# A change to a kernel

A Trainium2 kernel in raw Bass. Each change is traced through the code before it is run; then its result is given, and at the end why.

## The inputs

From the reference program:

~~~python
kernel_name = 'mk_xattn_ffn_d1_seqx_r2_0ca223'
~~~

The reference program's inputs, by name, type and shape:

~~~text
x: float32 [4, 1024, 1024]
ctx_1024: float32 [4, 1024, 512]
L0_xattn_in_proj_w: float32 [1024, 512]
L0_xattn_conv_w: float32 [1024, 4]
L0_xattn_conv_b: float32 [1024]
L0_xattn_x_proj_w: float32 [64, 1024]
L0_xattn_dt_proj_w: float32 [1024, 32]
L0_xattn_dt_proj_b: float32 [1024]
L0_xattn_A_log: float32 [1024, 16]
L0_xattn_D: float32 [1024]
L0_ffn_W_base: float32 [1024, 1024]
L0_ffn_b_base: float32 [1024]
L0_ffn_W_router: float32 [8, 1024]
L0_ffn_A_w: float32 [8, 8, 1024]
L0_ffn_B_w: float32 [8, 1024, 8]
~~~

## The kernel

This version passes the check below. Parts that the changes do not touch are left out, as marked.

~~~python
import concourse.bass as bass
from concourse import mybir
from collections import namedtuple
from contextlib import ExitStack
B, L, DM, DI, DS, DR = 4, 1024, 512, 1024, 16, 32
P = 128
NE = DI // P
NK = DM // P
NC = 4
H = 512
NEX, RANK = 8, 8
NH = NEX * RANK
NT = B * L // P
NBLK = B * NE
SCALE = 16.0 / RANK
EPS = 1e-5
HUGE = 3.4028234663852886e38
FP32, BF16 = mybir.dt.float32, mybir.dt.bfloat16
ALU = mybir.AluOpType
ACT = mybir.ActivationFunctionType
LOGEXP, SILU, SOFT = "natural_log_exp_and_others", "silu_and_others", "softplus"
LATE = 9
FIRST_SPLITS = 6
FIRST_TAIL = NBLK - LATE
RING, DECAYS, STATES, PRODS, DRIVES = 4, 4, 3, 3, 2
DECAY_AT = [(n - 2) % DS for n in range(DS)]
DECAY_AT[12] = DECAY_AT[13] = 10
FRONT = [[(0, 0), (0, 1), (1, 0)], [(1, 1), (2, 0), (2, 1)], [(3, 0), (3, 1)], [(4, 0), (4, 1), (5, 0)],
         [(5, 1), (6, 0), (6, 1)], [(7, 0), (7, 1)], [], []]
def front_halves():
    table = []
    for E in range(NBLK):
        b, r = E // NE, E % NE
        table.append([((b + 1) * NE + c, h) for c, h in FRONT[r]] if b + 1 < B else [])
    return table
HALVES = front_halves()
HALF_INDEX = {u: i for i, u in enumerate(u for row in HALVES for u in row)}
SPREAD_OUT = (((2, 3, 4, 4), (5, 6, 7, 8), (9, 10, 11, 12)), (6, 10, 14), (6, 10, 15))
IN_ONE_GO = (((5,), (8,), (12,)), (7, 10, 14), (7, 10, 15))
def front_plan(E):
    return SPREAD_OUT if E < LATE and E % NE < NE - 1 else IN_ONE_GO
COMPLETE = [[U for U, h in (HALVES[E - 1][2:] if E else []) + HALVES[E][:2] if h == 1] for E in range(NBLK)]
B_ROWS = (1, 3, 6, 8, 11, 14)
ON_POOL = [tuple(n for n in B_ROWS if n != 8 or len(HALVES[E]) > 1) for E in range(NBLK)]
P_STEPS = [(E, n) for E in range(NBLK) for n in ON_POOL[E]]
D_STEPS = [(E, n) for E in range(NBLK) for n in range(DS) if n not in ON_POOL[E]]
P_INDEX = {s: i for i, s in enumerate(P_STEPS)}
D_INDEX = {s: i for i, s in enumerate(D_STEPS)}
P_BEFORE = [sum(len(ON_POOL[e]) for e in range(E)) for E in range(NBLK + 1)]
D_BEFORE = [DS * E - P_BEFORE[E] for E in range(NBLK + 1)]
SPREAD = tuple(n for n in range(DS) if n not in ON_POOL[NBLK - 1])
Places = namedtuple("Places", "turned routed gates masks sums xnT")
def after(engine, semaphore, count):
    if count <= 0:
        return
    engine.wait_ge(semaphore, count)
def half(h):
    return slice(h * H, (h + 1) * H)
def program(nc, t_in, out):
    u_d, yy_d = (nc.dram_tensor(name, (B, DI, L), FP32, kind="Internal").ap() for name in ("u_d", "yy_d"))
    bc_d = nc.dram_tensor("bc_d", (B, 2 * DS, L), FP32, kind="Internal").ap()
    x_rows, u_rows, yy_tiles, out_tiles = (
        dram.rearrange("b (k p) l -> (b k) p l", p=P) for dram in (t_in["x"], u_d, yy_d, out))
    with ExitStack() as stack:
        def sb(name, shape, dt=FP32):
            return stack.enter_context(nc.sbuf_tensor(name, shape, dt))
        def sem(name):
            return stack.enter_context(nc.semaphore(name))
# ... lines 69 to 94 left out
        x1 = sb("x1", [P, 2, DI])
        xn = sb("xn", [P, DI])
        xnT = sb("xnT", [P, NE, P])
        hl = sb("hl", [P, NH + NEX + 6])
        left = sb("left", [P, NEX + 6])
        top = sb("top", [P, 8])
        g = sb("g", [P, NH + 1])
        gT = sb("gT", [NH + 1, P])
        eps, unit, rowsum, nmean, sumsq, lnvar, rstd, nbias, egap, esum, gate1, pause = (sb(n, [P, 1]) for n in (
            "eps", "unit", "rowsum", "nmean", "sumsq", "lnvar", "rstd", "nbias", "egap", "esum", "gate1", "pause"))
        row = [stack.enter_context(nc.psum_tensor(f"row{i}", [P, L], FP32)) for i in range(2)]
        y_ps = stack.enter_context(nc.psum_tensor("y_ps", [P, L], FP32))
        bank_a = stack.enter_context(nc.psum_tensor("bank_a", [P, H], FP32))
        bank_b = stack.enter_context(nc.psum_tensor("bank_b", [P, H], FP32))
        NHX = NH + NEX
        beside = Places((bank_a, bank_a), bank_a[:, 0:NHX], bank_b[0:NH + 1, 0:P], bank_b[:, 2 * P:2 * P + 2 * NEX],
                        (bank_a, bank_a), xnT)
        alone = [Places((row[0][:, 0:H], row[0][:, H:L]), row[1][:, 0:NHX], row[1][0:NH + 1, H:H + P],
                        row[1][:, 2 * P:2 * P + 2 * NEX], (bank_a, bank_b), place)
                 for place in (xnT, conv[:, 0, :].rearrange("p (k c) -> p k c", c=P))]
        def alone_at(j):
            return alone[(j - FIRST_TAIL) % 2]
        ch_in, ident_in, w_x_in, w_bdt_in, a_in, sel_in, dense_in = (sem(n) for n in (
            "ch_in", "ident_in", "w_x_in", "w_bdt_in", "a_in", "sel_in", "dense_in"))
        ctx_in = [sem(f"ctx_in{k}") for k in range(NK)]
        w_in_in = [sem(f"w_in_in{i}") for i in range(2)]
        us_in = [sem(f"us_in{i}") for i in range(NE)]
        c_in = [sem(f"c_in{i}") for i in range(RING)]
        b_in = [sem(f"b_in{i}") for i in range(len(B_ROWS))]
        u_out = [sem(f"u_out{i}") for i in range(2)]
        res_out = [sem(f"res_out{h}") for h in range(2)]
        x_tail, yy_tail = ([sem(f"{n}{j}") for j in range(FIRST_TAIL + 1, NT)] for n in ("x_tail", "yy_tail"))
        xrow_in, bc_out, u_again_in, yy_out, x_in, yyt_in = (sem(n) for n in (
            "xrow_in", "bc_out", "u_again_in", "yy_out", "x_in", "yyt_in"))
        x0_ready, x_ready, conv_begun, conv_step, conv_done, u_ready, u_used, us_used, xd_copied = (sem(n) for n in (
            "x0_ready", "x_ready", "conv_begun", "conv_step", "conv_done", "u_ready", "u_used", "us_used", "xd_copied"))
        first_begun, first_step, first_done, conv_first = (sem(n) for n in ("first_begun", "first_step", "first_done", "conv_first"))
        split_high, split_rest, split_mid, split_rest2, split_done = (sem(n) for n in (
            "split_high", "split_rest", "split_mid", "split_rest2", "split_done"))
        first_split = sem("first_split")
        dt_ready, v_copied, delta_ready, du_ready = (sem(n) for n in ("dt_ready", "v_copied", "delta_ready", "du_ready"))
        gsum_ready, gmean_ready, gsq_ready, glnvar_ready, grstd_ready, gbias_ready, sz_ready, gate_turned, gate_copied = (
            sem(n) for n in ("gsum_ready", "gmean_ready", "gsq_ready", "glnvar_ready", "grstd_ready", "gbias_ready",
                             "sz_ready", "gate_turned", "gate_copied"))
        a_step, skip_ready, skip_used, b_ready, pool_drive, dve_drive, decay_ready, scan_done, prod_ready, summed, yy_ready = (
            sem(n) for n in ("a_step", "skip_ready", "skip_used", "b_ready", "pool_drive", "dve_drive", "decay_ready",
                             "scan_done", "prod_ready", "summed", "yy_ready"))
        consts_set, x1_ready, rowsum_ready, nmean_ready, sumsq_ready, lnvar_ready, rstd_ready, nbias_ready, xn_ready = (
            sem(n) for n in ("consts_set", "x1_ready", "rowsum_ready", "nmean_ready", "sumsq_ready", "lnvar_ready",
                             "rstd_ready", "nbias_ready", "xn_ready"))
        xn_turned, xnT_ready, ra_ready, hl_ready, top_ready, rest_masked, left_ready, egap_ready, esum_ready = (
            sem(n) for n in ("xn_turned", "xnT_ready", "ra_ready", "hl_ready", "top_ready", "rest_masked", "left_ready",
                             "egap_ready", "esum_ready"))
        gate1_ready, mask_ready, gm_ready, g_ready, g_turned, gT_ready, o_ready, res_ready = (
            sem(n) for n in ("gate1_ready", "mask_ready", "gm_ready", "g_ready", "g_turned", "gT_ready", "o_ready", "res_ready"))
        def scan_of(step):
            return step[0] * DS + step[1] + 1
        def x1_place(j):
            if j <= FIRST_TAIL:
                return x1[:, j % 2, :]
            return ctx[:, j - FIRST_TAIL - 1, :] if j <= FIRST_TAIL + NK else c_rows[:, j - FIRST_TAIL - 1 - NK, :]
        def yy_place(j):
            if j <= FIRST_TAIL:
                return xn[:, :]
            k = j - FIRST_TAIL - 1
            return b_rows[:, k, :] if k < len(B_ROWS) else drive_rows[:, k - len(B_ROWS), :]
        def front_bank(E, i):
            return bank_a if front_plan(E) is SPREAD_OUT and i != 1 else bank_b
        block = stack.enter_context(nc.Block())
        @block.sync
        def _(sp):
            def load_ctx(b, k):
                if b == 1:
                    sp.wait_ge(x0_ready, NE)
                elif b > 1:
                    sp.wait_ge(us_used, (b - 1) * 2 * NE)
                sp.dma_start(ctx[:, k, :], t_in["ctx"][b, :, k, :]).then_inc(ctx_in[k], 16)
            def load_w_in(U):
                if U >= 2:
                    if U - 2 < NE:
                        sp.wait_ge(x0_ready, U - 1)
                    else:
                        sp.wait_ge(x_ready, HALF_INDEX[U - 2, 1] + 1)
                sp.dma_start(w_in[:, U % 2, :, :], t_in["w_in"][U % NE]).then_inc(w_in_in[U % 2], 16)
            def load_xrow(E):
                after(sp, gate_turned, 2 * E)
                sp.dma_start(xrow[:, :], x_rows[E]).then_inc(xrow_in, 16)
            def store_u(U):
                sp.wait_ge(u_ready, U + 1)
                sp.dma_start(u_rows[U], decay[:, U % DECAYS, :] if U < NE else conv[:, U % 2, :]).then_inc(u_out[U % 2], 16)
            def load_us(b, s):
                if s == 0:
                    for i in range(2):
                        sp.wait_ge(u_out[i], 16 * (b + 1) * (NE // 2))
                    sp.wait_ge(x_ready, HALF_INDEX[b * NE + NE - 1, 1] + 1)
                after(sp, us_used, (b - 1) * 2 * NE + s - NE + 1)
                h, c = s // NE, s % NE
                sp.dma_start(ctx[:, c // 2, half(c % 2)], u_rows[b * NE + c][:, half(h)]).then_inc(us_in[c], 16)
            def load_u_again(E):
                sp.wait_ge(u_out[E % 2], 16 * (E // 2 + 1))
                after(sp, skip_used, E)
                sp.dma_start(skip[:, :], u_rows[E]).then_inc(u_again_in, 16)
            def store_bc(b):
                sp.wait_ge(xd_copied, 2 * b + 2)
                sp.dma_start(bc_d[b], xd[0:2 * DS, :]).then_inc(bc_out, 16)
            def load_c(q):
                if q >= NBLK * DS:
                    return
                b, n = q // (NE * DS), q % DS
                sp.wait_ge(bc_out, 16 * (b + 1))
                after(sp, prod_ready, q - RING + 1)
                sp.dma_start(c_rows[:, q % RING, :], bc_d[b, DS + n:DS + n + 1, :].to_broadcast([P, L])).then_inc(c_in[q % RING], 16)
            def load_b(b, i):
                sp.wait_ge(bc_out, 16 * (b + 1))
                last = max([0] + [P_INDEX[s] + 1 for s in P_STEPS if s[0] < b * NE and s[1] == B_ROWS[i]])
                after(sp, pool_drive, last)
                sp.dma_start(b_rows[:, i, :], bc_d[b, B_ROWS[i]:B_ROWS[i] + 1, :].to_broadcast([P, L])).then_inc(b_in[i], 16)
            def store_yy(E):
                b, e = E // NE, E % NE
                sp.wait_ge(yy_ready, E + 1)
                sp.dma_start(yy_d[b, :, e * P:(e + 1) * P].rearrange("(k p) c -> p k c", p=P),
                             yy[:, :].rearrange("p (k c) -> p k c", c=P)).then_inc(yy_out, 16)
            def load_x(j):
                if j <= FIRST_TAIL:
                    after(sp, x1_ready, 2 * j)
                    for h in range(2):
                        after(sp, res_out[h], 16 * (j - 1))
                elif j <= FIRST_TAIL + NK:
                    sp.wait_ge(us_used, (B - 1) * 2 * NE)
                else:
                    sp.wait_ge(prod_ready, NBLK * DS)
                sp.dma_start(x1_place(j), x_rows[j]).then_inc(x_in if j <= FIRST_TAIL else x_tail[j - FIRST_TAIL - 1], 16)
            def load_yy(j, stored):
                sp.wait_ge(yy_out, 16 * stored)
                if j <= FIRST_TAIL:
                    after(sp, xn_turned, 2 * j)
                else:
                    sp.wait_ge(scan_done, NBLK * DS)
                sp.dma_start(yy_place(j), yy_tiles[j]).then_inc(yyt_in if j <= FIRST_TAIL else yy_tail[j - FIRST_TAIL - 1], 16)
            def store_half(j, h):
                sp.wait_ge(res_ready, 2 * j + h + 1)
                sp.dma_start(out_tiles[j][:, half(h)], x1_place(j)[:, half(h)]).then_inc(res_out[h], 16)
            load_ctx(0, 0)
            load_w_in(0)
            for k in range(1, NK):
                load_ctx(0, k)
            sp.dma_start(ch[:, :, :], t_in["chan"]).then_inc(ch_in, 16)
            load_xrow(0)
            load_w_in(1)
            sp.dma_start(w_x[:, :, :], t_in["w_x"]).then_inc(w_x_in, 16)
            sp.dma_start(a[:, :, :], t_in["a_log"]).then_inc(a_in, 16)
            sp.dma_start(ident[:, :], t_in["ident"]).then_inc(ident_in, 16)
            sp.dma_start(w_bdt[:, :], t_in["w_bdt"]).then_inc(w_bdt_in, 16)
            sp.dma_start(sel[:, :, :], t_in["pick"]).then_inc(sel_in, 16)
            for c in range(NE):
                load_w_in(c + 2)
                store_u(c)
            for k in range(NK):
                load_ctx(1, k)
            load_u_again(0)
            store_bc(0)
            load_b(0, 0)
            load_c(0)
            load_b(0, 1)
            for i in range(1, RING - 1):
                load_c(i)
            for i in range(2, len(B_ROWS)):
                load_b(0, i)
            sp.dma_start(w_ra[:, :, :], t_in["w_ra"]).then_inc(dense_in, 16)
            sp.dma_start(w_o[:, :, :], t_in["w_o"]).then_inc(dense_in, 16)
            def section(E, m):
                b, r, j = E // NE, E % NE, E - LATE
                load_c(E * DS + m + RING - 1)
                last = r == NE - 1 and b + 1 < B
                if last:
                    if m == 4:
                        store_bc(b + 1)
                    for i, n in enumerate(B_ROWS):
                        if m == max(n + 1, 6 + i):
                            load_b(b + 1, i)
                if m == 2 and j >= 1:
                    store_half(j - 1, 1)
                if m == 3:
                    if E:
                        store_yy(E - 1)
                    if j >= -1:
                        load_x(j + 1)
                if m == 4 and j >= -1:
                    load_yy(j + 1, E if r == 0 else E - 1)
                if m == 5 and E + 1 < NBLK:
                    load_xrow(E + 1)
                if m == 7 and E + 1 < NBLK:
                    load_u_again(E + 1)
                for i, at in enumerate((7, 10, 14)):
                    if m == at and len(HALVES[E]) > i and HALVES[E][i][1] == 1 and HALVES[E][i][0] + 2 < NBLK:
                        load_w_in(HALVES[E][i][0] + 2)
                if m == 13:
                    for U in COMPLETE[E]:
                        store_u(U)
                if m == 14 and j >= 0:
                    store_half(j, 0)
                if r == NE - 2 and b + 1 < B:
                    if m == 0:
                        for s in range(NE):
                            load_us(b + 1, s)
                    if 7 <= m <= 10:
                        for s in range(NE + 2 * (m - 7), NE + 2 * (m - 7) + 2):
                            load_us(b + 1, s)
                if r == NE - 1 and m == 5 and b + 2 < B:
                    for k in range(NK):
                        load_ctx(b + 2, k)
                if E == NBLK - 1 and m == 6:
                    for j in range(FIRST_TAIL + 1, FIRST_TAIL + 1 + NK):
                        load_x(j)
            for E in range(NBLK):
                for m in range(DS):
                    section(E, m)
            store_half(FIRST_TAIL - 1, 1)
            store_yy(NBLK - 1)
            for j in range(FIRST_TAIL + 1, NT):
                load_yy(j, NBLK)
                if j > FIRST_TAIL + NK:
                    load_x(j)
# ... lines 318 to 320 left out
            for i in range(2):
                sp.wait_ge(res_out[i], 16 * NT)
                sp.wait_ge(u_out[i], 16 * NBLK // 2)
            sp.wait_ge(bc_out, 16 * B)
        @block.tensor
        def _(pe):
            freed = [None]
            freed_a = [None]
            def take_bank_a():
                if freed_a[0] is not None:
                    pe.wait_ge(*freed_a[0])
            def take_bank_b():
                if freed[0] is not None:
                    pe.wait_ge(*freed[0])
            def project(E, i, ks):
# ... lines 336 to 347 left out
                for k in ks:
                    last = nc.tensor.matmul(bank[:, :], w_in[:, U % 2, k, :], ctx[:, k, half(h)], start=(k == 0), stop=(k == NK - 1))
                if NK - 1 in ks:
                    last.then_inc(x_ready, 1)
                    (freed_a if bank is bank_a else freed)[0] = conv_done, HALF_INDEX[U, h] + 1
            def dt_half(E, h):
                take_bank_b()
                pe.wait_ge(xd_copied, 2 * (E // NE) + h + 1)
                nc.tensor.matmul(bank_b[:, :], w_bdt[96:96 + DR, E % NE * P:(E % NE + 1) * P], xd[96:96 + DR, half(h)],
                                 start=True, stop=True).then_inc(dt_ready, 1)
                freed[0] = v_copied, 2 * E + h - 1
            def turn_gate(E, h):
                take_bank_b()
                if h == 0:
                    pe.wait_ge(sz_ready, E + 1)
                for c in range(NE // 2):
                    last = nc.tensor.transpose(bank_b[:, c * P:(c + 1) * P], xrow[:, h * H + c * P:h * H + (c + 1) * P], ident[:, :])
                last.then_inc(gate_turned, 1)
                freed[0] = gate_copied, 2 * E + h + 1
            def reduce_u(b, h, cs):
                if 0 in cs:
                    take_bank_b()
                for c in cs:
                    pe.wait_ge(us_in[c], 16 * (2 * (b - 1) + h + 1))
                    last = nc.tensor.matmul(bank_b[:, :], w_x[:, c, :], ctx[:, c // 2, half(c % 2)], start=(c == 0), stop=(c == NE - 1))
                    last.then_inc(us_used, 1)
                if NE - 1 in cs:
                    freed[0] = xd_copied, 2 * b + h + 1
            def spread(E, n):
                q = E * DS + n
                if E == 0 and n == 0:
                    pe.wait_ge(first_split, FIRST_SPLITS)
                elif n == 0 and E % NE == 0:
                    pe.wait_ge(split_done, E // NE)
                after(pe, scan_done, q - 1)
                for h in range(2):
                    last = nc.tensor.matmul(row[n % 2][:, half(h)], sel[:, SPREAD.index(n), :], parts[:, E // NE % 2, half(h)], start=True, stop=True)
                last.then_inc(b_ready, 1)
            def turn_into_y(source, first, last_one):
                for i in range(NE):
                    last = nc.tensor.matmul(y_ps[:, i * P:(i + 1) * P], source[:, i * P:(i + 1) * P], ident[:, :],
                                            start=(first and i % (H // P) == 0), stop=last_one, is_transpose=True, skip_group_check=True)
                return last
            def add_skip(E):
                pe.wait_ge(skip_ready, E + 1)
                turn_into_y(skip, False, False).then_inc(skip_used, 1)
            def add_up(q):
                E, n = q // DS, q % DS
                if n == 0:
                    after(pe, yy_ready, E)
                pe.wait_ge(prod_ready, q + 1)
                turn_into_y(prod[:, q % PRODS, :], n == 0, n == DS - 1).then_inc(summed, 1)
            def turn(j, i, at, single):
                if i == 0:
                    pe.wait_ge(xn_ready, j + 1)
                if not single:
                    pe.wait_ge(xnT_ready, 2 * j - 1 + i)
                elif i == 0:
                    if j == 0:
                        take_bank_a()
# ... lines 408 to 410 left out
                for c in range(NE // 2):
                    k = (NE // 2) * i + c
                    last = nc.tensor.transpose(at.turned[i][:, c * P:(c + 1) * P], xn[:, k * P:(k + 1) * P], ident[:, :])
                last.then_inc(xn_turned, 1)
            def route(j, at):
                pe.wait_ge(xnT_ready, 2 * j + 2)
                after(pe, hl_ready, j)
                for k in range(NE):
                    last = nc.tensor.matmul(at.routed, at.xnT[:, k, :], w_ra[:, k, :], start=(k == 0), stop=(k == NE - 1))
                last.then_inc(ra_ready, 1)
            def product(j, h, ks, at, single):
                if 0 in ks and single:
                    if h == 0:
                        pe.wait_ge(hl_ready, j + 1)
                    else:
                        pe.wait_ge(res_ready, 2 * j + 1)
                elif 0 in ks:
                    pe.wait_ge(res_ready, 2 * j if j == FIRST_TAIL else 2 * j - 1 + h)
                for k in ks:
                    nc.tensor.matmul(at.sums[h][:, :], at.xnT[:, k, :], w_o[:, k, half(h)], start=(k == 0), stop=False)
            def turn_gates(j, at, single):
                pe.wait_ge(g_ready, j + 1)
                if single:
                    take_bank_b()
                nc.tensor.transpose(at.gates, g[:, :], ident[:, :]).then_inc(g_turned, 1)
                freed[0] = gT_ready, j + 1
            def experts(j, h, at):
                pe.wait_ge(gT_ready, j + 1)
                nc.tensor.matmul(at.sums[h][:, :], gT[:, :], w_bdt[0:NH + 1, half(h)], start=False, stop=True).then_inc(o_ready, 1)
            def project_first(c):
                after(pe, first_done, c - 1)
                pe.wait_ge(w_in_in[c % 2], 16 * (c // 2 + 1))
                for k in range(NK):
                    if c == 0:
                        pe.wait_ge(ctx_in[k], 16)
                    for h in range(2):
                        last = nc.tensor.matmul(row[c % 2][:, half(h)], w_in[:, c % 2, k, :], ctx[:, k, half(h)],
                                                start=(k == 0), stop=(k == NK - 1), skip_group_check=True)
                last.then_inc(x0_ready, 1)
            def reduce_first(c):
                pe.wait_ge(u_ready, c + 1)
                for h in range(2):
                    last = nc.tensor.matmul(y_ps[:, half(h)], w_x[:, c, :], decay[:, c % DECAYS, half(h)], start=(c == 0), stop=(c == NE - 1),
                                            skip_group_check=True)
                last.then_inc(u_used, 1)
# ... lines 456 to 464 left out
            for h in range(2):
                pe.wait_ge(xd_copied, h + 1)
                nc.tensor.matmul(row[0][:, half(h)], w_bdt[96:96 + DR, 0:P], xd[96:96 + DR, half(h)], start=True, stop=True).then_inc(dt_ready, 1)
            pe.wait_ge(ident_in, 16)
            pe.wait_ge(sel_in, 16)
            pe.wait_ge(delta_ready, 1)
            spread(0, 0)
            def section(E, m):
# ... lines 473 to 498 left out
                if dense:
                    if m in (6, 7, 9, 10):
                        k = 2 * (6, 7, 9, 10).index(m)
                        product(j, 0, [k, k + 1], beside, True)
                    if m == 11:
# ... lines 504 to 509 left out
                if dense:
                    if m >= 13:
                        product(j, 1, range(3 * (m - 13), min(3 * (m - 13) + 3, NE)), beside, True)
                    if m == 15:
                        experts(j, 1, beside)
# ... lines 515 to 522 left out
            add_up(NBLK * DS - 1)
            pe.wait_ge(scan_done, NBLK * DS)
            for i in range(2):
                turn(FIRST_TAIL, i, alone_at(FIRST_TAIL), False)
# ... lines 527 to 542 left out
        def _(act):
            def table(name):
                nc.scalar.preload_act_table_set(name)
            def gate_sum(E):
                act.wait_ge(xrow_in, 16 * (E + 1))
                after(act, gmean_ready, E)
                nc.scalar.activation(xrow[:, :], xrow[:, :], ACT.Copy, accum_out=gsum[:, :]).then_inc(gsum_ready, 1)
                act.wait_ge(gsum_ready, E + 1)
                after(act, gbias_ready, E)
                nc.scalar.activation(gmean[:, :], gsum[:, :], ACT.Copy, scale=-1.0 / DI).then_inc(gmean_ready, 1)
            def gate_squares(E):
                act.wait_ge(gmean_ready, E + 1)
                after(act, dve_drive, D_BEFORE[max(E - 1, 0)])
                after(act, pool_drive, P_BEFORE[max(E - 1, 0)])
                after(act, glnvar_ready, E)
                nc.scalar.activation(du[:, E % 2, :], xrow[:, :], ACT.Square, bias=gmean[:, :], accum_out=gsq[:, :]).then_inc(gsq_ready, 1)
            def gate_scale(E):
                act.wait_ge(gsq_ready, E + 1)
                after(act, grstd_ready, E)
                nc.scalar.activation(glnvar[:, :], gsq[:, :], ACT.Ln, bias=eps[:, :], scale=1.0 / DI).then_inc(glnvar_ready, 1)
                act.wait_ge(glnvar_ready, E + 1)
                after(act, sz_ready, E)
                nc.scalar.activation(grstd[:, :], glnvar[:, :], ACT.Exp, scale=-0.5).then_inc(grstd_ready, 1)
                act.wait_ge(grstd_ready, E + 1)
                nc.scalar.activation(gbias[:, :], gmean[:, :], ACT.Copy, scale=grstd[:, :]).then_inc(gbias_ready, 1)
            def gate_rows(E):
                act.wait_ge(gbias_ready, E + 1)
                nc.scalar.activation(xrow[:, :], xrow[:, :], ACT.Silu, bias=gbias[:, :], scale=grstd[:, :]).then_inc(sz_ready, 1)
            def take_gate(E, h):
                act.wait_ge(gate_turned, 2 * E + h + 1)
                after(act, yy_ready, E)
                nc.scalar.activation(gate[:, half(h)], bank_b[:, :], ACT.Copy).then_inc(gate_copied, 1)
            def take_v(E, h):
                act.wait_ge(dt_ready, 2 * E + h + 1)
                after(act, du_ready, E - 1)
                nc.scalar.activation(delta[:, E % 2, half(h)], bank_b[:, :], ACT.Identity,
                                     bias=ch[:, E % NE, NC + 1:NC + 2]).then_inc(v_copied, 1)
            def soften(E):
                if E:
                    act.wait_ge(v_copied, 2 * E)
                    nc.scalar.activation(delta[:, E % 2, :], delta[:, E % 2, :], ACT.Softplus).then_inc(delta_ready, 1)
                else:
                    act.wait_ge(dt_ready, 2)
                    nc.scalar.activation(delta[:, 0, :], row[0][:, :], ACT.Softplus, bias=ch[:, 0, NC + 1:NC + 2]).then_inc(delta_ready, 1)
            def begin_conv(E, i):
                U, h = HALVES[E][i]
                c = U % NE
                bias, tap = ch[:, c, NC:NC + 1], ch[:, c, NC - 1:NC]
                if h == 0:
                    if U >= NE + 2:
                        act.wait_ge(u_out[U % 2], 16 * (U // 2))
                    nc.scalar.activation(conv[:, U % 2, H:H + NC - 1], bias.to_broadcast([P, NC - 1]), ACT.Copy)
                act.wait_ge(x_ready, HALF_INDEX[U, h] + 1)
                new = slice(0, H) if h == 0 else slice(H + NC - 1, L)
                nc.scalar.activation(conv[:, U % 2, new], front_bank(E, i)[:, (NC - 1) * h:], ACT.Identity, bias=bias, scale=tap).then_inc(conv_begun, 1)
            def finish_u(U):
                if U >= NE:
                    act.wait_ge(conv_done, HALF_INDEX[U, 1] + 1)
                    u = conv[:, U % 2, :]
                else:
                    act.wait_ge(first_done, U + 1)
                    u = decay[:, U % DECAYS, :]
                nc.scalar.activation(u, u, ACT.Silu).then_inc(u_ready, 1)
            def take_xd(b, h):
                if b == 0:
                    act.wait_ge(u_used, NE)
                else:
                    act.wait_ge(us_used, ((b - 1) * 2 + h + 1) * NE)
                    act.wait_ge(dt_ready, 2 * NE * b)
                    act.wait_ge(bc_out, 16 * b)
                    after(act, split_rest2, b - 1)
                source = y_ps[:, half(h)] if b == 0 else bank_b[:, :]
                nc.scalar.activation(xd[:, half(h)], source, ACT.Copy).then_inc(xd_copied, 1)
            def split_first(b):
                act.wait_ge(xd_copied, 2 * b + 2)
                after(act, b_ready, D_BEFORE[(b - 1) * NE])
                nc.scalar.activation(parts[:, b % 2, :], xd[0:96, :], ACT.Copy).then_inc(split_high, 1)
            def split_second(b):
                act.wait_ge(split_rest, b)
                for p in (32, 64):
                    last = nc.scalar.activation(parts[p:p + 32, b % 2, :], xd[p:p + 32, :], ACT.Copy)
                last.then_inc(split_mid, 1)
            def split_third(b):
                act.wait_ge(split_rest2, b)
                nc.scalar.activation(parts[64:96, b % 2, :], xd[64:96, :], ACT.Copy).then_inc(split_done, 1)
            def make_decay(E, n):
                q = E * DS + n
                if n == 0:
                    act.wait_ge(delta_ready, E + 1)
                if (E, n) in P_INDEX:
                    after(act, scan_done, q - 1)
                    to = row[n % 2]
                else:
                    i = D_INDEX[E, n]
                    if i >= DECAYS:
                        act.wait_ge(scan_done, scan_of(D_STEPS[i - DECAYS]))
                    else:
                        act.wait_ge(u_out[i % 2], 16 * (NE // 2))
                    to = decay[:, i % DECAYS, :]
                nc.scalar.activation(to[:, :], delta[:, E % 2, :], ACT.Exp, scale=a[:, E % NE, n:n + 1]).then_inc(decay_ready, 1)
            def scale_skip(E):
                act.wait_ge(du_ready, E + 1)
                nc.scalar.activation(skip[:, :], skip[:, :], ACT.Copy, scale=a[:, E % NE, DS:DS + 1]).then_inc(skip_ready, 1)
            def row_sum(j):
                act.wait_ge(x1_ready, 2 * j + 2)
                after(act, xn_turned, 2 * j)
                after(act, nmean_ready, j)
                nc.scalar.activation(xn[:, :], x1_place(j), ACT.Copy, accum_out=rowsum[:, :]).then_inc(rowsum_ready, 1)
                act.wait_ge(rowsum_ready, j + 1)
                after(act, xn_ready, j)
                nc.scalar.activation(nmean[:, :], rowsum[:, :], ACT.Copy, scale=-1.0 / DI).then_inc(nmean_ready, 1)
            def squares(j):
                act.wait_ge(nmean_ready, j + 1)
                nc.scalar.activation(xn[:, :], x1_place(j), ACT.Square, bias=nmean[:, :], accum_out=sumsq[:, :]).then_inc(sumsq_ready, 1)
            def inverse_std(j):
                act.wait_ge(sumsq_ready, j + 1)
                nc.scalar.activation(lnvar[:, :], sumsq[:, :], ACT.Ln, bias=eps[:, :], scale=1.0 / DI).then_inc(lnvar_ready, 1)
                act.wait_ge(lnvar_ready, j + 1)
                nc.scalar.activation(rstd[:, :], lnvar[:, :], ACT.Exp, scale=-0.5).then_inc(rstd_ready, 1)
                act.wait_ge(rstd_ready, j + 1)
                nc.scalar.activation(nbias[:, :], nmean[:, :], ACT.Copy, scale=rstd[:, :]).then_inc(nbias_ready, 1)
            def normalise(j):
                act.wait_ge(nbias_ready, j + 1)
                nc.scalar.activation(xn[:, :], x1_place(j), ACT.Identity, bias=nbias[:, :], scale=rstd[:, :]).then_inc(xn_ready, 1)
            def take_turned(j, i, at, single):
                act.wait_ge(xn_turned, 2 * j + i + 1)
                if not single:
                    act.wait_ge(o_ready, 2 * j if j == FIRST_TAIL else 2 * j - 2)
                k = (NE // 2) * i
                nc.scalar.activation(at.xnT[:, k:k + NE // 2, :], at.turned[i][:, :], ACT.Copy).then_inc(xnT_ready, 1)
            def take_routing(j, at):
                act.wait_ge(ra_ready, j + 1)
                after(act, g_ready, j)
                nc.scalar.activation(hl[:, 0:NHX], at.routed, ACT.Copy).then_inc(hl_ready, 1)
            def exp_gap(j):
                act.wait_ge(top_ready, j + 1)
                after(act, mask_ready, j)
                nc.scalar.activation(egap[:, :], top[:, 0:1], ACT.Exp, bias=top[:, 1:2], scale=-1.0).then_inc(egap_ready, 1)
                act.wait_ge(egap_ready, j + 1)
                after(act, gate1_ready, j)
                nc.scalar.activation(esum[:, :], egap[:, :], ACT.Identity, bias=unit[:, :], scale=1.0 / SCALE).then_inc(esum_ready, 1)
            def take_gates(j, at):
                act.wait_ge(g_turned, j + 1)
                nc.scalar.activation(gT[:, :], at.gates, ACT.Copy).then_inc(gT_ready, 1)
            def begin_first(c):
                act.wait_ge(x0_ready, c + 1)
                if c >= DECAYS:
                    act.wait_ge(u_used, c - DECAYS + 1)
                    act.wait_ge(u_out[c % 2], 16 * ((c - DECAYS) // 2 + 1))
                nc.scalar.activation(decay[:, c % DECAYS, :], row[c % 2][:, :], ACT.Identity, bias=ch[:, c, NC:NC + 1],
                                     scale=ch[:, c, NC - 1:NC]).then_inc(first_begun, 1)
# ... lines 694 to 805 left out
        def _(dve):
# ... lines 807 to 810 left out
            def taps_first(c):
                dve.wait_ge(first_begun, c + 1)
                for back in range(1, NC):
                    if back > 1:
                        dve.wait_ge(first_step, c * (NC - 2) + back - 1)
                    nc.vector.scalar_tensor_tensor(decay[:, c % DECAYS, back:], row[c % 2][:, 0:L - back], ch[:, c, NC - 1 - back:NC - back],
                                                   decay[:, c % DECAYS, back:], ALU.mult, ALU.add).then_inc(first_step if back < NC - 1 else first_done, 1)
            def taps(E, i):
                U, h = HALVES[E][i]
                c, k, bank = U % NE, HALF_INDEX[U, h], front_bank(E, i)
                dve.wait_ge(conv_begun, k + 1)
                if h == 1:
                    nc.vector.scalar_tensor_tensor(conv[:, U % 2, H:H + NC - 1], bank[:, 0:NC - 1], ch[:, c, NC - 1:NC],
                                                   conv[:, U % 2, H:H + NC - 1], ALU.mult, ALU.add).then_inc(conv_first, 1)
                    dve.wait_ge(conv_first, U - NE + 1)
                for back in range(1, NC):
                    if back > 1:
                        dve.wait_ge(conv_step, k * (NC - 2) + back - 1)
                    end = min(h * H + H + back, L)
                    to = conv[:, U % 2, h * H + back:end]
                    nc.vector.scalar_tensor_tensor(to, bank[:, 0:end - h * H - back], ch[:, c, NC - 1 - back:NC - back],
                                                   to, ALU.mult, ALU.add).then_inc(conv_step if back < NC - 1 else conv_done, 1)
            def drive(E, n):
                if n == 0:
                    dve.wait_ge(du_ready, E + 1)
                dve.wait_ge(b_ready, D_INDEX[E, n] + 1)
                nc.vector.tensor_tensor(row[n % 2][:, :], du[:, E % 2, :], row[n % 2][:, :], ALU.mult).then_inc(dve_drive, 1)
            def scan(E, n):
# ... lines 839 to 848 left out
                after(dve, prod_ready, q - STATES + 1)
                nc.vector.tensor_tensor_scan(state[:, q % STATES, :], factor, term, 0.0, ALU.mult, ALU.add).then_inc(scan_done, 1)
            def gated_y(E):
                dve.wait_ge(summed, E * DS + DS)
                dve.wait_ge(gate_copied, 2 * E + 2)
                after(dve, yy_out, E * 16)
                nc.vector.tensor_tensor(yy[:, :], gate[:, :], y_ps[:, :], ALU.mult).then_inc(yy_ready, 1)
            def largest(j):
                dve.wait_ge(hl_ready, j + 1)
                after(dve, egap_ready, j)
                nc.vector.memset(pause[:, :], 0.0)
                nc.vector.max(top[:, :], hl[:, NH:NHX]).then_inc(top_ready, 1)
                dve.wait_ge(top_ready, j + 1)
                nc.vector.memset(top[:, 2:], -HUGE).then_inc(rest_masked, 1)
                dve.wait_ge(consts_set, 4)
                dve.wait_ge(rest_masked, j + 1)
                nc.vector.match_replace(left[:, :], top[:, :], hl[:, NH:], HUGE).then_inc(left_ready, 1)
            def first_gate(j):
                dve.wait_ge(esum_ready, j + 1)
                nc.vector.reciprocal(gate1[:, :], esum[:, :]).then_inc(gate1_ready, 1)
            def gates(j, at):
                dve.wait_ge(egap_ready, j + 1)
                nc.vector.tensor_scalar(at.masks[:, 0:NEX], hl[:, NH:NHX], top[:, 0:1], egap[:, :],
                                        ALU.is_equal, ALU.max).then_inc(mask_ready, 1)
                dve.wait_ge(mask_ready, j + 1)
                dve.wait_ge(left_ready, j + 1)
# ... lines 875 to 883 left out
            def add_residual(j, h, at):
                dve.wait_ge(o_ready, 2 * j + h + 1)
                x = x1_place(j)[:, half(h)]
                nc.vector.tensor_tensor(x, x, at.sums[h][:, :], ALU.add).then_inc(res_ready, 1)
            dve.wait_ge(ch_in, 16)
            for c in range(NE):
# ... lines 890 to 902 left out
            def section(E, m):
# ... lines 904 to 918 left out
                if dense and m == 10:
                    if r == NE - 2 and b + 1 < B:
                        dve.wait_ge(xd_copied, 2 * (b + 1) + 1)
                    elif len(HALVES[E]) > 1:
                        dve.wait_ge(conv_done, HALF_INDEX[HALVES[E][1]] + 1)
                    elif r == NE - 1 and b + 1 < B:
                        dve.wait_ge(v_copied, 2 * (E + 1))
                    else:
# ... lines 927 to 936 left out
            def choose(j):
                largest(j)
                first_gate(j)
                gates(j, alone_at(j))
            choose(FIRST_TAIL)
            for j in range(FIRST_TAIL, NT):
                add_residual(j, 0, alone_at(j))
                if j + 1 < NT:
                    choose(j + 1)
                add_residual(j, 1, alone_at(j))
        @block.gpsimd
        def _(pool):
            def make_du(E):
                pool.wait_ge(delta_ready, E + 1)
                pool.wait_ge(u_again_in, 16 * (E + 1))
                after(pool, dve_drive, D_BEFORE[max(E - 1, 0)])
                nc.gpsimd.tensor_tensor(du[:, E % 2, :], delta[:, E % 2, :], skip[:, :], ALU.mult).then_inc(du_ready, 1)
            def drive(E, n):
                i, k = P_INDEX[E, n], B_ROWS.index(n)
                if n == B_ROWS[0]:
                    pool.wait_ge(du_ready, E + 1)
                pool.wait_ge(b_in[k], 16 * (E // NE + 1))
                if i >= DRIVES:
                    pool.wait_ge(scan_done, scan_of(P_STEPS[i - DRIVES]))
                nc.gpsimd.tensor_tensor(drive_rows[:, i % DRIVES, :], du[:, E % 2, :], b_rows[:, k, :], ALU.mult).then_inc(pool_drive, 1)
            def product(q):
                pool.wait_ge(c_in[q % RING], 16 * (q // RING + 1))
                pool.wait_ge(scan_done, q + 1)
                after(pool, summed, q - PRODS + 1)
                nc.gpsimd.tensor_tensor(prod[:, q % PRODS, :], state[:, q % STATES, :], c_rows[:, q % RING, :], ALU.mult).then_inc(prod_ready, 1)
            def add_x(j, h):
                if h == 0 and j <= FIRST_TAIL:
                    pool.wait_ge(x_in, 16 * (j + 1))
                    pool.wait_ge(yyt_in, 16 * (j + 1))
                elif h == 0:
                    pool.wait_ge(x_tail[j - FIRST_TAIL - 1], 16)
                    pool.wait_ge(yy_tail[j - FIRST_TAIL - 1], 16)
                x = x1_place(j)[:, half(h)]
                nc.gpsimd.tensor_tensor(x, x, yy_place(j)[:, half(h)], ALU.add).then_inc(x1_ready, 1)
            def split_rest_of(b, first):
                if first:
                    pool.wait_ge(split_high, b)
                    pool.wait_ge(bc_out, 16 * (b + 1))
                else:
                    pool.wait_ge(split_mid, b)
                nc.gpsimd.tensor_tensor(xd[0:96, :], xd[0:96, :], parts[:, b % 2, :], ALU.subtract).then_inc(split_rest if first else split_rest2, 1)
            make_du(0)
            drive(0, B_ROWS[0])
            def section(E, m):
                b, r, j = E // NE, E % NE, E - LATE
                step = (E + (m + 2) // DS, (m + 2) % DS)
                if step in P_INDEX:
                    drive(*step)
                product(E * DS + m)
                if j >= -1 and m in (7, 10):
                    add_x(j + 1, (7, 10).index(m))
                if r == NE - 1 and b + 1 < B and m in (6, 8):
                    split_rest_of(b + 1, m == 6)
                if m == 12 and E + 1 < NBLK:
                    make_du(E + 1)
            for E in range(NBLK):
                for m in range(DS):
                    section(E, m)
            for j in range(FIRST_TAIL + 1, NT):
                for h in range(2):
                    add_x(j, h)
def kernel(**inputs):
    import numpy as np
    import concourse.bacc as bacc
    from concourse.bass_utils import run_bass_kernel_spmd as run
    i = {k: np.asarray(v) for k, v in inputs.items()}
    w_x = i["L0_xattn_x_proj_w"]
    bc = w_x[DR:]
    pick = np.zeros((96, len(SPREAD), P), np.float32)
    for k, n in enumerate(SPREAD):
        pick[n::32, k, :] = 1.0
    def by_partition(columns):
        return columns.reshape(NE, P, -1).transpose(1, 0, 2)
    w_bdt = np.zeros((P, DI), np.float32)
    w_bdt[0:NH] = i["L0_ffn_B_w"].transpose(0, 2, 1).reshape(NH, DI)
    w_bdt[NH] = i["L0_ffn_b_base"]
    w_bdt[96:96 + DR] = i["L0_xattn_dt_proj_w"].T
    w_in = i["L0_xattn_in_proj_w"].reshape(NE, P, NK, P)
    arrays = {
        "x": i["x"],
        "ctx": i["ctx_1024"].reshape(B, L, NK, P).transpose(0, 3, 2, 1),
        "w_in": w_in.transpose(0, 3, 2, 1),
# ... lines 1024 to 1034 left out
    for name, a in arrays.items():
        arrays[name] = a = np.ascontiguousarray(a)
        t[name] = nc.dram_tensor(f"in_{name}", a.shape, mybir.dt.from_np(a.dtype), kind="ExternalInput").ap()
    out = nc.dram_tensor("out", (B, L, DI), FP32, kind="ExternalOutput").ap()
    program(nc, t, out)
    r = run(nc, [{f"in_{name}": a for name, a in arrays.items()}], core_ids=[0])
    return r.results[0]["out"]
~~~

## The check

Each version is built for the chip and then run in the instruction-level simulator with its race detector on. The run must end, and the outputs must be finite and agree with the reference within bounds. A version can fail by a data race, a semaphore race, a deadlock, NaN or inf, wrong values, a read of memory that it has not written, or a refusal by the build. The simulator fills memory that was never written with NaN and refuses most reads of bytes that still belong to an earlier tile. The race detector takes semaphore waits and drains, with what follows from them, as order. Queue order serves between TensorE's matmuls and transposes, except in the row-tile case below; on another engine it does not order a compute instruction's write after an earlier compute instruction's read, whatever the distance. It also counts as data races, when nothing orders them, two engines on one PSUM bank and 32-partition quadrant, reads included; two matmuls from different row tiles of one tiling mode into one bank and quadrant; and two Pool instructions in which different Q7 cores both read or both write the same 16 partitions, the cores being counted from each operand's start partition. A wait on an engine's compute instruction covers its earlier compute instructions. Most reads of SBUF or PSUM bytes last written under another tensor's name are refused, padding included.

## Change 1, to the kernel above

~~~diff
--- before.py
+++ after.py
@@ -124,8 +124,8 @@
         u_out = [sem(f"u_out{i}") for i in range(2)]
         res_out = [sem(f"res_out{h}") for h in range(2)]
         x_tail, yy_tail = ([sem(f"{n}{j}") for j in range(FIRST_TAIL + 1, NT)] for n in ("x_tail", "yy_tail"))
-        xrow_in, bc_out, u_again_in, yy_out, x_in, yyt_in = (sem(n) for n in (
-            "xrow_in", "bc_out", "u_again_in", "yy_out", "x_in", "yyt_in"))
+        xrow_in, bc_out, u_again_in, yy_out, x_in = (sem(n) for n in (
+            "xrow_in", "bc_out", "u_again_in", "yy_out", "x_in"))
         x0_ready, x_ready, conv_begun, conv_step, conv_done, u_ready, u_used, us_used, xd_copied = (sem(n) for n in (
             "x0_ready", "x_ready", "conv_begun", "conv_step", "conv_done", "u_ready", "u_used", "us_used", "xd_copied"))
         first_begun, first_step, first_done, conv_first = (sem(n) for n in ("first_begun", "first_step", "first_done", "conv_first"))
@@ -153,9 +153,9 @@
             if j <= FIRST_TAIL:
                 return x1[:, j % 2, :]
             return ctx[:, j - FIRST_TAIL - 1, :] if j <= FIRST_TAIL + NK else c_rows[:, j - FIRST_TAIL - 1 - NK, :]
+        def sums_of_x1(j):
+            return 16 * min(j, FIRST_TAIL + 1) + 2 * max(0, j - FIRST_TAIL - 1)
         def yy_place(j):
-            if j <= FIRST_TAIL:
-                return xn[:, :]
             k = j - FIRST_TAIL - 1
             return b_rows[:, k, :] if k < len(B_ROWS) else drive_rows[:, k - len(B_ROWS), :]
         def front_bank(E, i):
@@ -216,7 +216,7 @@
                              yy[:, :].rearrange("p (k c) -> p k c", c=P)).then_inc(yy_out, 16)
             def load_x(j):
                 if j <= FIRST_TAIL:
-                    after(sp, x1_ready, 2 * j)
+                    after(sp, x1_ready, sums_of_x1(j))
                     for h in range(2):
                         after(sp, res_out[h], 16 * (j - 1))
                 elif j <= FIRST_TAIL + NK:
@@ -226,11 +226,8 @@
                 sp.dma_start(x1_place(j), x_rows[j]).then_inc(x_in if j <= FIRST_TAIL else x_tail[j - FIRST_TAIL - 1], 16)
             def load_yy(j, stored):
                 sp.wait_ge(yy_out, 16 * stored)
-                if j <= FIRST_TAIL:
-                    after(sp, xn_turned, 2 * j)
-                else:
-                    sp.wait_ge(scan_done, NBLK * DS)
-                sp.dma_start(yy_place(j), yy_tiles[j]).then_inc(yyt_in if j <= FIRST_TAIL else yy_tail[j - FIRST_TAIL - 1], 16)
+                sp.wait_ge(scan_done, NBLK * DS)
+                sp.dma_start(yy_place(j), yy_tiles[j]).then_inc(yy_tail[j - FIRST_TAIL - 1], 16)
             def store_half(j, h):
                 sp.wait_ge(res_ready, 2 * j + h + 1)
                 sp.dma_start(out_tiles[j][:, half(h)], x1_place(j)[:, half(h)]).then_inc(res_out[h], 16)
@@ -279,8 +276,6 @@
                         store_yy(E - 1)
                     if j >= -1:
                         load_x(j + 1)
-                if m == 4 and j >= -1:
-                    load_yy(j + 1, E if r == 0 else E - 1)
                 if m == 5 and E + 1 < NBLK:
                     load_xrow(E + 1)
                 if m == 7 and E + 1 < NBLK:
@@ -644,7 +639,7 @@
                 act.wait_ge(du_ready, E + 1)
                 nc.scalar.activation(skip[:, :], skip[:, :], ACT.Copy, scale=a[:, E % NE, DS:DS + 1]).then_inc(skip_ready, 1)
             def row_sum(j):
-                act.wait_ge(x1_ready, 2 * j + 2)
+                act.wait_ge(x1_ready, sums_of_x1(j + 1))
                 after(act, xn_turned, 2 * j)
                 after(act, nmean_ready, j)
                 nc.scalar.activation(xn[:, :], x1_place(j), ACT.Copy, accum_out=rowsum[:, :]).then_inc(rowsum_ready, 1)
@@ -965,14 +960,15 @@
                 after(pool, summed, q - PRODS + 1)
                 nc.gpsimd.tensor_tensor(prod[:, q % PRODS, :], state[:, q % STATES, :], c_rows[:, q % RING, :], ALU.mult).then_inc(prod_ready, 1)
             def add_x(j, h):
-                if h == 0 and j <= FIRST_TAIL:
-                    pool.wait_ge(x_in, 16 * (j + 1))
-                    pool.wait_ge(yyt_in, 16 * (j + 1))
-                elif h == 0:
+                if h == 0:
                     pool.wait_ge(x_tail[j - FIRST_TAIL - 1], 16)
                     pool.wait_ge(yy_tail[j - FIRST_TAIL - 1], 16)
                 x = x1_place(j)[:, half(h)]
                 nc.gpsimd.tensor_tensor(x, x, yy_place(j)[:, half(h)], ALU.add).then_inc(x1_ready, 1)
+            def add_yy(j, stored):
+                pool.wait_ge(x_in, 16 * (j + 1))
+                pool.wait_ge(yy_out, 16 * stored)
+                nc.gpsimd.dma_start(x1_place(j), yy_tiles[j], accum_op=ALU.add).then_inc(x1_ready, 16)
             def split_rest_of(b, first):
                 if first:
                     pool.wait_ge(split_high, b)
@@ -988,8 +984,8 @@
                 if step in P_INDEX:
                     drive(*step)
                 product(E * DS + m)
-                if j >= -1 and m in (7, 10):
-                    add_x(j + 1, (7, 10).index(m))
+                if j >= -1 and m == 6:
+                    add_yy(j + 1, E if r == 0 else E - 1)
                 if r == NE - 1 and b + 1 < B and m in (6, 8):
                     split_rest_of(b + 1, m == 6)
                 if m == 12 and E + 1 < NBLK:
~~~

### Trace

1. The hunks in diff order:
 - Semaphores: `yyt_in` is gone from the list.
 - New `sums_of_x1(j)`; `yy_place` loses its `xn` branch.
 - `load_x`: the `x1_ready` threshold goes from `2 * j` to `sums_of_x1(j)`.
 - `load_yy`: only the tail form is left (`scan_done`, `yy_tail`); the `xn_turned` wait goes.
 - Sync section: the call of `load_yy` at `m == 4` goes.
 - `row_sum`: the threshold is now `sums_of_x1(j + 1)`.
 - Pool: `add_x` handles the tail only; new `add_yy` adds yy from DRAM into `x1` with an accumulating DMA that raises `x1_ready` by 16.
 - Pool section: two `add_x` calls at m 7 and 10 become one `add_yy` at m 6.

2. Names. FIRST_TAIL = 32 - 9 = 23. `yy_place` is called in `load_yy` and `add_x`, and both are now reached only for j in 24..31, so k = 0..7: six `b_rows` and two `drive_rows`. `yy_tail[j - 24]` has 8 entries. No printed line still names `yyt_in`.

3. Legality of the new instruction. `nc.gpsimd.dma_start(x1_place(j), yy_tiles[j], accum_op=ALU.add)` goes from DRAM to SBUF, fp32 on both sides, [128, 1024]. The Trainium skill's DMA page allows accumulate during DMA only from GpSimd, which is the issuer here, and no cast or transpose is involved. Each destination element is named once. A row is 4 KiB, so descriptors are few. The increment is 16, a multiple of 16, as a DMA must have.

4. Which tiles. Pool section has `j >= -1 and m == 6`, j = E - 9, so E = 8 adds tile 0, E = 20 adds tile 12 and E = 31 adds tile 23. `load_x(j + 1)` at m 3 covers the same 0..23. Each tile is loaded once and added once.

5. Does the accumulate meet another access of its bytes? The same page warns that an accumulate reads and later writes its destination with nothing held in between. Before it, `pool.wait_ge(x_in, 16 * (j + 1))` covers the load of tile j. `x_in` loads are one at a time: `load_x(j)` waits for `x1_ready` at `sums_of_x1(j)` = 16j, the full count of accumulate j-1, which itself waited for load j-1. After it, `row_sum(j)` waits for 16(j+1); squares, normalise, residual and store follow from that through `nmean_ready`, `nbias_ready`, and `res_ready`. The slot j % 2 last held j-2, whose stores are covered by `res_out[h]` at 16(j-1). That chain is whole.

6. Is the DRAM source written? `yy_out` at 16 * stored, with stored E for r == 0 and E - 1 otherwise. E = 8: tile 0 needs blocks 0..7, 8 stores, threshold 128. E = 15: tile 7 needs 8, 14 are awaited. E = 16: tile 8 needs 16 and awaits 16. E = 31: tile 23 needs 24, 30 are awaited. Stores are serial, since `gated_y` waits for `yy_out` at 16E before it rewrites `yy`, so a partial count of a later store cannot stand in.

7. Does the earlier place on Pool close a cycle? Pool now blocks at m 6, after `product(E*16+6)`, instead of at m 7. At r == 0 it needs store_yy(E-1). `product(E*16+3)` already waits for `summed` at E*16+1, and `add_up(E*16)` waits for `yy_ready` E, so gated_y(E-1) is done by then. Sync reaches m 3 once `load_c(E*16+6)` sees `prod_ready` E*16+3, three products into the block. At m 2 it also needs `store_half(j-1, 1)`, thus add_residual(j-1, 1) on VectorE. With Pool stopped after product 6, `prod_ready - STATES` still lets scan 8 pass, and the drive for step 8, where it is Pool's, was issued at the start of m 6. PE's product(j, 0) starts at m 6 in `bank_a`, the bank that residual j-1 must have left, so that residual belongs earlier. Its exact place in VectorE's section is left out; the printed order leaves two scans of slack.

8. Neighbours on Pool at m 6: in r == 7 `split_rest_of(b+1, True)` follows add_yy. Sync's load_x and store_yy are at m 3, before `store_bc` at m 4, so neither needs that split. This closes.

9. The removed `xn_turned` wait protected the load into `xn`, which no longer exists. `row_sum` still has `after(act, xn_turned, 2 * j)` before it writes `xn`. `xn`'s first access is now row_sum's write, so no unwritten read arises.

10. Counts of `x1_ready`: sums_of_x1(1) = 16, (13) = 208, (24) = 384, (25) = 386, (32) = 400. The tail adds 2 per tile by `tensor_tensor`. `load_x` uses it to j = 23 only: 368. Row sums use 16..400. The counts agree with the increments.

11. Can mixed increments meet the wait for 384? Accumulate 23 is issued at E = 31, m 6, and Pool does not wait for its completion. add_x(24..31) could contribute up to 16 ones, so 368 + 16 would also reach 384 if nothing ordered them. add_x(24, 0) waits for `yy_tail[0]`, and that load waits for `scan_done` 512 and `yy_out` 512. Scan 511 needs decay (31, 15) from ScalarE, which runs in program order. If row_sum(23) stands in ScalarE's section 31 before that decay, its 384 wait is passed before `scan_done` 512, and no tail increment can serve it. If it stands after the loop, nothing printed orders the two.

12. Correction of scope for step 11: ScalarE's section is among the left-out lines 694 to 805, so the place of row_sum(23) is not visible. The printed hints favour the section: adds used to end at m 10 of the same section, PE turns tile 23 directly after `scan_done` 512, and in the ordinary blocks turn(j) had to finish near the start of section j + 9, which leaves the end of the previous section for the row sum, squares and normalise. For tail tiles 24 on, all increments are single-engine and in order.

13. Weighing. Operands, thresholds, slots, and the cycle check hold. The riskiest new access is the accumulate into `x1`, closed by `pool.wait_ge(x_in, 16 * (j + 1))` ahead of it and row_sum's wait for 16(j+1) behind it. The remaining doubt is a semaphore race on `x1_ready` at the handover from DMA to compute increments, which rests on an unseen line. The forecast is a pass, with that race as the likeliest failure.

Verdict before the run: it passes the check (chance of passing: 69 in 100).

### Result

The version failed with a semaphore race.

~~~text
SemaphoreRace: Pool (I-21367) increments semaphore 200:x1_ready from 384 to 385 and is not ordered after Activation (I-14173)'s wait for it >= 384, which can be met by Pool (I-21322) (incremented it to 384) and also by Pool (I-21322) (incremented it to 384) and this update: on hardware the wait may pass after either.
~~~

## Trying a fix

Step 11 found this handover: I-14173 is `row_sum(23)` waiting for 384, I-21322 is accumulate 23, and I-21367 is `add_x(24, 0)`, raising 384 to 385. Pool needs a wait for the accumulate's full count before its first tail add, wherever ScalarE's wait stands.

~~~diff
--- before.py
+++ after.py
@@ -994,4 +994,5 @@
                 for m in range(DS):
                     section(E, m)
+            pool.wait_ge(x1_ready, sums_of_x1(FIRST_TAIL + 1))
             for j in range(FIRST_TAIL + 1, NT):
                 for h in range(2):
~~~

An increment that a wait did not count is safe once it is ordered after those it counted. Pool's wait for 384 puts all 16 tail increments after accumulate 23. That accumulate is already issued and needs nothing later from Pool, so no cycle arises. Earlier accumulates are chained through `load_x` and `x_in`. The remaining risk is a second race, hidden so far, from the removed Sync waits. Chance of passing: 88 in 100.

The patched version stopped with an error in the simulator.

~~~text
RuntimeError: Attempt to update semaphore #200 x1_ready but it's being used by a software dma
~~~

### A second try, on top of the first

The first try ordered the handover, so its race is not what this message reports; a second fault now shows, and the patch fell short of it. Semaphore 200, `x1_ready`, is raised by `add_yy` through a DMA issued from GpSimd, 24 times 16, and then by `tensor_tensor` in `add_x`, 16 times 1. The simulator refuses such an update of a semaphore that a software DMA uses, and a wait does not alter that. The Trainium skill's DMA page likewise says to dedicate a semaphore to DMA. The change set this off by making accumulates raise `x1_ready`. The repair has to give each kind its own semaphore: accumulates keep `x1_ready`, read at 16 per tile up to 384, and tail adds take a new one, read at 2 to 16. Pool's extra wait can go.

~~~diff
--- before.py
+++ after.py
@@ -125,6 +125,6 @@
         res_out = [sem(f"res_out{h}") for h in range(2)]
         x_tail, yy_tail = ([sem(f"{n}{j}") for j in range(FIRST_TAIL + 1, NT)] for n in ("x_tail", "yy_tail"))
-        xrow_in, bc_out, u_again_in, yy_out, x_in = (sem(n) for n in (
-            "xrow_in", "bc_out", "u_again_in", "yy_out", "x_in"))
+        xrow_in, bc_out, u_again_in, yy_out, x_in, x1_tail = (sem(n) for n in (
+            "xrow_in", "bc_out", "u_again_in", "yy_out", "x_in", "x1_tail"))
         x0_ready, x_ready, conv_begun, conv_step, conv_done, u_ready, u_used, us_used, xd_copied = (sem(n) for n in (
             "x0_ready", "x_ready", "conv_begun", "conv_step", "conv_done", "u_ready", "u_used", "us_used", "xd_copied"))
@@ -154,6 +154,4 @@
                 return x1[:, j % 2, :]
             return ctx[:, j - FIRST_TAIL - 1, :] if j <= FIRST_TAIL + NK else c_rows[:, j - FIRST_TAIL - 1 - NK, :]
-        def sums_of_x1(j):
-            return 16 * min(j, FIRST_TAIL + 1) + 2 * max(0, j - FIRST_TAIL - 1)
         def yy_place(j):
             k = j - FIRST_TAIL - 1
@@ -217,5 +215,5 @@
             def load_x(j):
                 if j <= FIRST_TAIL:
-                    after(sp, x1_ready, sums_of_x1(j))
+                    after(sp, x1_ready, 16 * j)
                     for h in range(2):
                         after(sp, res_out[h], 16 * (j - 1))
@@ -640,5 +638,8 @@
                 nc.scalar.activation(skip[:, :], skip[:, :], ACT.Copy, scale=a[:, E % NE, DS:DS + 1]).then_inc(skip_ready, 1)
             def row_sum(j):
-                act.wait_ge(x1_ready, sums_of_x1(j + 1))
+                if j <= FIRST_TAIL:
+                    act.wait_ge(x1_ready, 16 * (j + 1))
+                else:
+                    act.wait_ge(x1_tail, 2 * (j - FIRST_TAIL))
                 after(act, xn_turned, 2 * j)
                 after(act, nmean_ready, j)
@@ -965,5 +966,5 @@
                     pool.wait_ge(yy_tail[j - FIRST_TAIL - 1], 16)
                 x = x1_place(j)[:, half(h)]
-                nc.gpsimd.tensor_tensor(x, x, yy_place(j)[:, half(h)], ALU.add).then_inc(x1_ready, 1)
+                nc.gpsimd.tensor_tensor(x, x, yy_place(j)[:, half(h)], ALU.add).then_inc(x1_tail, 1)
             def add_yy(j, stored):
                 pool.wait_ge(x_in, 16 * (j + 1))
@@ -994,5 +995,4 @@
                 for m in range(DS):
                     section(E, m)
-            pool.wait_ge(x1_ready, sums_of_x1(FIRST_TAIL + 1))
             for j in range(FIRST_TAIL + 1, NT):
                 for h in range(2):
~~~

Only DMAs now raise `x1_ready` and only Pool compute raises the new semaphore, so neither the refused mix nor the race at 384 can recur. Row sums of tiles 24 to 31 wait for 2 to 16, matching two adds per tile. The new semaphore takes the place of the removed `yyt_in`, so the total is the original one. A left-out user of `x1_ready`, or a later hidden race, is the remaining risk. Chance of passing: 87 in 100.

The patched version passed the check.

The run confirms that with separate semaphores neither the race nor the simulator's refusal remains; the patched version was not run on a chip. The patch cures both faults. The accumulating DMA and the earlier place on Pool stay. It gives up only the single count for both kinds of add, and drops the Pool wait of the first try. The printed lines show no other semaphore raised by both kinds.

## Why change 1 failed

In the passing kernel `x1_ready` rose only from Pool compute instructions on one queue, so its count named one add. After the change, `add_x(24, 0)` waits only for `x_tail[0]` and `yy_tail[0]`, which rest on `us_used`, `scan_done` and `yy_out`. None of these covers tile 23's DMA or ScalarE's wait, and Pool issues that DMA without waiting for it. An increment that a wait did not count, but that could stand in for one it counted, is safe only when ordered after the wait, or after the increments that it counted.

The second rule is separate. The simulator refuses a compute update of a semaphore that a software DMA uses, even after a wait for the full count.

The result on a chip could be wrong. The Trainium skill's DMA page says the 16 engines finish independently and only the full 16 means landed, so 15 increments and one from `add_x` could let `row_sum(23)` read a partly accumulated tile. It would take a very late DMA. Not run.

The trace in hindsight. Step 11 reached the first fault, though 15 of the DMA's increments and one add already suffice: "368 + 16 would also reach 384 if nothing ordered them". Step 12 then set it aside because "The printed hints favour the section". Being inside section 31 is not enough: the wait must stand before a ScalarE instruction on which the add rests, such as the last decay that `scan_done` 512 needs or the gate copy that `yy_out` 512 needs through `gated_y(31)`.

`DECAY_AT[n]` is `(n - 2) % DS` except for n = 13, which likely puts decay 15 at m = 13. Step 12's own inference put the row sum at "the end of the previous section", which is section 31 for tile 23. Together they make a wait behind the last decay likely, so that `scan_done` 512 would not cover it, and the message shows that `yy_out` 512 does not either.

The trace did not find the second fault. Step 10 compared only totals, "The counts agree with the increments", and step 11 spoke of "mixed increments" without asking whether a semaphore may take both kinds. Asking that would have called for two semaphores, as in the patched version, and both faults would have gone together.

Step 7 miscounts slightly. With `prod_ready` at E*16+7, `q - STATES + 1` admits the scan of step 9 as well, and 9 is not in `B_ROWS`, so the slack is three scans, not two. Its conclusion stands.

To carry over. When a change makes a DMA raise a semaphore that a compute engine also raises, give each its own semaphore and recount the thresholds of every wait. A wait for the DMA's full 16 can order the handover, but the simulator still refuses a compute update of a semaphore that a software DMA uses.
